# A change to a kernel

A Trainium2 kernel in Tile for eight cores. Each change is traced through the code before it is run; then its result is given, and at the end why.

## The inputs

From the reference program:

~~~python
kernel_name = 'mk_flamingo_gated_d2_seqx_r4_683667'
~~~

The reference program's inputs, by name, type and shape, before any split over the cores:

~~~text
x: bfloat16 [8, 256, 256]
ctx_1024: bfloat16 [8, 256, 256]
g_xattn: bfloat16 [2]
g_ffn: bfloat16 [2]
L0_ffn_gate_w: bfloat16 [32, 256]
L0_ffn_gate_bias: bfloat16 [32]
L0_ffn_w_gate: bfloat16 [32, 128, 256]
L0_ffn_w_up: bfloat16 [32, 128, 256]
L0_ffn_w_down: bfloat16 [32, 256, 128]
L0_ffn_sh_gate: bfloat16 [256, 256]
L0_ffn_sh_up: bfloat16 [256, 256]
L0_ffn_sh_down: bfloat16 [256, 256]
L1_xattn_Wq: bfloat16 [256, 256]
L1_xattn_bq: bfloat16 [256]
L1_xattn_Wk: bfloat16 [256, 256]
L1_xattn_bk: bfloat16 [256]
L1_xattn_Wv: bfloat16 [256, 256]
L1_xattn_bv: bfloat16 [256]
L1_xattn_Wo: bfloat16 [256, 256]
L1_xattn_bo: bfloat16 [256]
L1_ffn_gate_w: bfloat16 [2, 256]
L1_ffn_w1: bfloat16 [2, 256, 1024]
L1_ffn_b1: bfloat16 [2, 1024]
L1_ffn_w2: bfloat16 [2, 1024, 256]
L1_ffn_b2: bfloat16 [2, 256]
L1_ffn_sw1: bfloat16 [256, 1024]
L1_ffn_sb1: bfloat16 [1024]
L1_ffn_sw2: bfloat16 [1024, 256]
L1_ffn_sb2: bfloat16 [256]
~~~

## The kernel

This version passes the check below.

~~~python
import numpy as np
import ml_dtypes
from concourse import mybir, bass
BF = mybir.dt.bfloat16
F32 = mybir.dt.float32
ACTF = mybir.ActivationFunctionType
ALU = mybir.AluOpType
AX = mybir.AxisListType
NEG = -1.0e30
I32 = mybir.dt.int32
RSQ_MAGIC = float(0x5F3759DF - (1 << 22))
GROUPS = [list(range(8))]
def input_shard_spec():
    r = ("core_a", "core_b", "hbm")
    return {
        "x": (r, None, None),
        "ctx_1024": (r, None, None),
        "L0_ffn_w_gate": (r, None, None),
        "L0_ffn_w_up": (r, None, None),
        "L0_ffn_w_down": (r, None, None),
    }
def _constants():
    i = np.arange(128)
    ident = np.eye(128)
    d = i[None, :] - i[:, None]
    t0 = np.where(d >= 0, 0.9 ** np.clip(d, 0, None), 0.0)
    t1 = 0.9 ** (d + 128.0)
    b = lambda a: a.astype(np.float32).astype(ml_dtypes.bfloat16)
    t0h, t1h = b(t0), b(t1)
    t0l, t1l = b(t0 - t0h.astype(np.float64)), b(t1 - t1h.astype(np.float64))
    k = np.arange(192)
    m0 = np.where(np.abs(i[:, None] - k[None]) <= 64, 0.0, NEG)
    m1 = np.where(np.abs(64 + i[:, None] - k[None]) <= 64, 0.0, NEG)
    mt = np.where(np.abs(d) <= 64, 0.0, NEG)
    j = np.arange(64)
    mb = np.concatenate([np.where(j[:, None] <= j[None], 0.0, NEG), np.where(j[None] <= j[:, None], 0.0, NEG)], 0)
    parts = [t0h, t0l, t1h, t1l, ident, m0, m1, mt, mb]
    out = np.concatenate([b(np.asarray(p, dtype=np.float32)) for p in parts], 1)
    offs, o = [], 0
    for p in parts:
        offs.append((o, o + p.shape[1]))
        o += p.shape[1]
    return out, offs
def kernel(tc, ins, outs):
    ET = mybir.EngineType
    with tc.manual_schedule(engines={ET.PE, ET.Activation, ET.DVE, ET.SP}):
        _body(tc, ins, outs)
def _body(tc, ins, outs):
    nc = tc.nc
    V, S, P, T, D = nc.vector, nc.scalar, nc.gpsimd, nc.tensor, nc.sync
    out = outs[0]
    cst_np, offs = _constants()
    cst_d = nc.inline_tensor(cst_np, name="cst")
    with (
        tc.sbuf_pool(name="keep", bufs=1) as kp,
        tc.sbuf_pool(name="work", bufs=2) as wp,
        tc.sbuf_pool(name="moe", bufs=6) as mp,
        tc.psum_pool(name="psg", bufs=3) as pg,
        tc.psum_pool(name="psa", bufs=4) as pa,
        tc.psum_pool(name="pso", bufs=1) as po,
    ):
        def gbank(dt=F32, name="g"):
            return pg.tile([128, 512 if dt == F32 else 1024], dt, name=name, tag="g")
        def abank(dt=F32, name="a"):
            return pa.tile([128, 512 if dt == F32 else 1024], dt, name=name, tag="a")
        def obank(dt=F32, name="o"):
            return po.tile([128, 512 if dt == F32 else 1024], dt, name=name, tag="o")
        def K(shape, dt, name):
            return kp.tile(shape, dt, name=name)
        def cp(eng, o, i):
            if eng is S:
                S.copy(o, i)
            else:
                eng.tensor_copy(o, i)
        def mm(o, l, r, start, stop):
            T.matmul(o, l, r, start=start, stop=stop, skip_group_check=True)
        x_sb = K([128, 2, 256], BF, "x_sb")
        c_sb = K([128, 2, 256], BF, "c_sb")
        cst = K([128, cst_np.shape[1]], BF, "cst_sb")
        gw = K([32, 256], BF, "gw")
        nT = offs[4][1]
        D.dma_start(out=x_sb[:], in_=ins["x"][0].rearrange("(a p) f -> p a f", p=128))
        D.dma_start(out=c_sb[:], in_=ins["ctx_1024"][0].rearrange("(a p) f -> p a f", p=128))
        D.dma_start(out=cst[:, 0:nT], in_=cst_d[:, 0:nT])
        C = [cst[:, a:b] for a, b in offs]
        t0h, t0l, t1h, t1l, ident, mS0, mS1, mT, mB = C
        gts = K([128, 4], F32, "gts")
        graw = K([128, 4], BF, "graw")
        P.dma_start(out=graw[:, 0:2], in_=ins["g_xattn"][:].partition_broadcast(128))
        P.dma_start(out=graw[:, 2:4], in_=ins["g_ffn"][:].partition_broadcast(128))
        gbias = K([128, 32], BF, "gbias")
        P.dma_start(out=gbias[:], in_=ins["L0_ffn_gate_bias"][:].partition_broadcast(128))
        D.dma_start(out=gw[:], in_=ins["L0_ffn_gate_w"][:, :])
        weg = K([128, 4, 256], BF, "weg")
        weu = K([128, 4, 256], BF, "weu")
        wed = K([128, 4, 256], BF, "wed")
        D.dma_start(out=weg[:], in_=ins["L0_ffn_w_gate"].rearrange("e i h -> i e h"))
        D.dma_start(out=weu[:], in_=ins["L0_ffn_w_up"].rearrange("e i h -> i e h"))
        D.dma_start(out=wed[:], in_=ins["L0_ffn_w_down"].rearrange("e (p a) i -> p e (a i)", a=2))
        shg = K([128, 2, 256], BF, "shg")
        shu = K([128, 2, 256], BF, "shu")
        shd = K([128, 2, 256], BF, "shd")
        wk = K([128, 2, 256], BF, "wk")
        wv = K([128, 2, 256], BF, "wv")
        wq = K([128, 2, 256], BF, "wq")
        wo = K([128, 2, 256], BF, "wo")
        for t_, n_ in ((shg, "L0_ffn_sh_gate"), (shu, "L0_ffn_sh_up"), (shd, "L0_ffn_sh_down"),
                       (wk, "L1_xattn_Wk"), (wv, "L1_xattn_Wv"), (wq, "L1_xattn_Wq"), (wo, "L1_xattn_Wo")):
            D.dma_start(out=t_[:], in_=ins[n_].rearrange("(a p) f -> p a f", p=128))
        brow = K([8, 4, 32], BF, "brow")
        P.memset(brow[:].rearrange("r j d -> r (j d)"), 0.0)
        D.dma_start(out=brow[0:4, :, 0:16], in_=ins["L1_xattn_bq"].rearrange("(s j d) -> s j d", s=4, j=4))
        D.dma_start(out=brow[4:8, :, 0:16], in_=ins["L1_xattn_bk"].rearrange("(s j d) -> s j d", s=4, j=4))
        bvo = K([1, 2, 256], BF, "bvo")
        D.dma_start(out=bvo[0:1, 0, :], in_=ins["L1_xattn_bv"][:].unsqueeze(0))
        D.dma_start(out=bvo[0:1, 1, :], in_=ins["L1_xattn_bo"][:].unsqueeze(0))
        D.dma_start(out=cst[:, nT:], in_=cst_d[:, nT:])
        gw1b = K([128, 2, 256], BF, "gw1b")
        D.dma_start(out=gw1b[:].rearrange("p a f -> p (a f)"), in_=ins["L1_ffn_gate_w"].rearrange("a f -> (a f)").partition_broadcast(128))
        ones = K([128, 512], BF, "ones")
        V.memset(ones[:], 1.0)
        identf = K([128, 128], F32, "identf")
        wkT = K([128, 2, 4, 4, 32], BF, "wkT")
        wqT = K([128, 2, 4, 4, 32], BF, "wqT")
        vv = K([128, 2, 16, 17], BF, "vv")
        mpad = K([128, 2, 4, 128], BF, "mpad")
        P.tensor_copy(identf[:], ident)
        P.memset(wkT[:].rearrange("p c s j d -> p (c s j d)"), 0.0)
        P.memset(wqT[:].rearrange("p c s j d -> p (c s j d)"), 0.0)
        P.memset(vv[:].rearrange("p a h d -> p (a h d)"), 1.0)
        P.memset(mpad[:].rearrange("p a s c -> p (a s c)"), 0.0)
        w1 = K([128, 3, 2, 1024], BF, "w1")
        w2 = K([128, 24, 256], BF, "w2")
        b1r = K([24, 128], BF, "b1r")
        b2r = K([3, 256], BF, "b2r")
        def load_ffn(gate, first):
            if first:
                D.dma_start(out=b1r[0:16, :], in_=ins["L1_ffn_b1"].rearrange("e (k p) -> (e k) p", p=128))
                D.dma_start(out=b1r[16:24, :], in_=ins["L1_ffn_sb1"].rearrange("(k p) -> k p", p=128))
                D.dma_start(out=b2r[0:2, :], in_=ins["L1_ffn_b2"][:, :])
                D.dma_start(out=b2r[2:3, :], in_=ins["L1_ffn_sb2"][:].unsqueeze(0))
            for e in ((2,) if first else (0, 1)):
                P.tensor_copy(w1[0:1, e, 0, 0:1], gate)
                P.tensor_copy(w2[0:1, 8 * e, 0:1], gate)
                w1d = ins["L1_ffn_sw1"] if e == 2 else ins["L1_ffn_w1"][e]
                w2d = ins["L1_ffn_sw2"] if e == 2 else ins["L1_ffn_w2"][e]
                D.dma_start(out=w1[:, e], in_=w1d.rearrange("(c p) h -> p c h", p=128))
                D.dma_start(out=w2[:, 8 * e:8 * e + 8], in_=w2d.rearrange("(k p) f -> p k f", p=128))
        def rsqrt(rs, var, name):
            vh = wp.tile([128, 1], F32, name="vh_" + name)
            na = wp.tile([128, 1], F32, name="na_" + name)
            V.tensor_scalar(vh[:], var, 1e-5, 0.5, ALU.add, ALU.mult)
            yield
            V.tensor_scalar(rs.bitcast(I32), vh[:].bitcast(I32), -0.5, RSQ_MAGIC, ALU.mult, ALU.add)
            yield
            for _ in range(2):
                V.scalar_tensor_tensor(na[:], rs, vh[:], rs, ALU.mult, ALU.mult)
                yield
                V.scalar_tensor_tensor(rs, na[:], 1.5, rs, ALU.subtract, ALU.mult)
                yield
        def rsqrt_act(rs, var):
            S.activation(rs, var, ACTF.Ln, bias=eps[:])
            S.activation(rs, rs, ACTF.Exp, scale=-0.5)
        def run(g, n=1000):
            for _ in range(n):
                if next(g, "end") == "end":
                    return False
            return True
        def robin(*gs):
            gs = list(gs)
            while gs:
                gs = [g for g in gs if run(g, 1)]
        eps = K([128, 1], F32, "eps")
        V.memset(eps[:], 1e-5)
        wps = obank(name="warm")
        for _ in range(5):
            mm(wps[:], ones[:, 0:128], ones[:], True, True)
        csq = K([128, 2, 256], F32, "csq")
        chi = K([128, 2, 256], BF, "chi")
        clo = K([128, 2, 256], BF, "clo")
        for a in range(2):
            S.activation(csq[:, a, :], c_sb[:, a, :], ACTF.Square)
        S.activation(gts[:], graw[:], ACTF.Tanh)
        tgx0, tgx1, tgf0, tgf1 = (gts[:, k:k + 1] for k in range(4))
        x1 = K([128, 2, 256], F32, "x1")
        hln = K([128, 2, 256], F32, "hln")
        hhi = K([128, 2, 2, 128], BF, "hhi")
        hlo = K([128, 2, 2, 128], BF, "hlo")
        mva = K([128, 2, 2], F32, "mv_a")
        rsa = K([128, 2], F32, "rs_a")
        Rps = [abank(name="Rps"), abank(name="Rps")]
        def xstats(tt):
            st = wp.tile([128, 6], F32, name="st_a")
            V.bn_stats(st[:], x_sb[:, tt, :])
            yield
            V.bn_aggr(mva[:, tt, :], st[:])
            yield
            rs = rsa[:, tt:tt + 1]
            yield from rsqrt(rs, mva[:, tt, 1:2], "a")
            V.tensor_tensor(rs, rs, tgx0, ALU.mult)
            yield
        def csplit():
            for a in range(2):
                yield
                V.tensor_tensor(chi[:, a, :], c_sb[:, a, :], c_sb[:, a, :], ALU.mult)
            for a in range(2):
                yield
                V.tensor_tensor(clo[:, a, :], csq[:, a, :], chi[:, a, :], ALU.subtract)
        robin(xstats(0), xstats(1), csplit())
        for n, (m, c_) in enumerate(((t0h, chi), (t0l, chi), (t0h, clo))):
            mm(Rps[0][:, 0:256], m, c_[:, 0, :], n == 0, n == 2)
        for n, (m, c_, a) in enumerate(((t1h, chi, 0), (t1l, chi, 0), (t0h, chi, 1), (t0l, chi, 1), (t1h, clo, 0), (t0h, clo, 1))):
            mm(Rps[1][:, 0:256], m, c_[:, a, :], n == 0, n == 5)
        def ln0(tt):
            if tt:
                yield
                yield
            tmp = wp.tile([128, 256], F32, name="tmpA")
            V.scalar_tensor_tensor(tmp[:], x_sb[:, tt, :], mva[:, tt, 0:1], Rps[tt][:, 0:256], ALU.subtract, ALU.mult)
            yield
            V.scalar_tensor_tensor(x1[:, tt, :], tmp[:], rsa[:, tt:tt + 1], x_sb[:, tt, :], ALU.mult, ALU.add)
            yield
            st = wp.tile([128, 6], F32, name="st_b")
            mv = wp.tile([128, 2], F32, name="mv_b")
            rs = wp.tile([128, 1], F32, name="rs_b")
            V.bn_stats(st[:], x1[:, tt, :])
            yield
            V.bn_aggr(mv[:], st[:])
            yield
            yield from rsqrt(rs[:], mv[:, 1:2], "b")
            V.tensor_scalar(hln[:, tt, :], x1[:, tt, :], mv[:, 0:1], rs[:], ALU.subtract, ALU.mult)
        robin(ln0(0), ln0(1))
        gwT = K([128, 2, 32], BF, "gwT")
        ps = obank(BF, name="gwtp")
        for c in range(2):
            T.transpose(ps[:, c * 32:(c + 1) * 32], gw[:, c * 128:(c + 1) * 128], ident[:32, :32])
        S.copy(gwT[:].rearrange("p c e -> p (c e)"), ps[:, 0:64])
        shgT = K([128, 2, 256], BF, "shgT")
        shuT = K([128, 2, 256], BF, "shuT")
        shdT = K([128, 2, 256], BF, "shdT")
        wvT = K([128, 2, 256], BF, "wvT")
        woT = K([128, 2, 256], BF, "woT")
        wegT = K([128, 4, 2, 128], BF, "wegT")
        weuT = K([128, 4, 2, 128], BF, "weuT")
        wedT = K([128, 4, 256], BF, "wedT")
        def e_t(src, dst, e2, eng, bk):
            ps = bk(BF, name="wtp")
            for ee in range(2):
                for c in range(2):
                    T.transpose(ps[:, (ee * 2 + c) * 128:(ee * 2 + c + 1) * 128], src[:, e2 * 2 + ee, c * 128:(c + 1) * 128], ident)
            cp(eng, dst[:, e2 * 2:e2 * 2 + 2].rearrange("p e c i -> p (e c i)"), ps[:, 0:512])
        def d_t(e2, eng, bk):
            ps = bk(BF, name="wtp")
            for ee in range(2):
                for a in range(2):
                    T.transpose(ps[:, (ee * 2 + a) * 128:(ee * 2 + a + 1) * 128], wed[:, e2 * 2 + ee, a * 128:(a + 1) * 128], ident)
            for ee in range(2):
                cp(eng, wedT[:, e2 * 2 + ee, :].rearrange("i (p a) -> i a p", a=2), ps[:, ee * 256:(ee + 1) * 256].rearrange("i (a p) -> i a p", a=2))
        def sq_t(src, dst, eng, bk):
            ps = bk(BF, name="wtp")
            for c in range(2):
                for o in range(2):
                    T.transpose(ps[:, c * 256 + o * 128:c * 256 + (o + 1) * 128], src[:, o, c * 128:(c + 1) * 128], ident)
            cp(eng, dst[:].rearrange("p c o -> p (c o)"), ps[:, 0:512])
        def sq_tp(src, dst, scale, bk):
            ps = bk(BF, name="wtp")
            for c in range(2):
                for o in range(2):
                    T.transpose(ps[:, c * 256 + o * 128:c * 256 + (o + 1) * 128], src[:, o, c * 128:(c + 1) * 128], ident)
            for c in range(2):
                S.activation(dst[:, c, :, :, 0:16], ps[:, c * 256:(c + 1) * 256].rearrange("p (s j d) -> p s j d", s=4, j=4), ACTF.Copy, scale=scale)
        e_t(weg, wegT, 0, S, gbank)
        e_t(weg, wegT, 1, S, gbank)
        e_t(weu, weuT, 0, S, gbank)
        e_t(weu, weuT, 1, S, gbank)
        def h_t(tt):
            tps = abank(name="tps")
            for c in range(2):
                T.transpose(tps[:, c * 128:(c + 1) * 128], hln[:, tt, c * 128:(c + 1) * 128], identf[:])
            S.copy(hhi[:, tt].rearrange("p c t -> p (c t)"), tps[:, 0:256])
            V.tensor_tensor(hlo[:, tt].rearrange("p c t -> p (c t)"), tps[:, 0:256], hhi[:, tt].rearrange("p c t -> p (c t)"), ALU.subtract)
        d_t(0, S, gbank)
        d_t(1, S, gbank)
        sq_t(shg, shgT, S, gbank)
        h_t(0)
        sq_t(shu, shuT, S, gbank)
        sq_t(shd, shdT, S, gbank)
        h_t(1)
        every = K([128, 2, 8, 2, 128], BF, "every")
        with tc.collective(replica_groups=GROUPS, shared_outs=[every[:]], sems=2) as cc:
            incs = [cc.remote_dma_broadcast_einops(
                every[:, tt].rearrange("p r c t -> p r (c t)"), hhi[:, tt].rearrange("p c t -> p (c t)"),
                remote_sem=cc.sems[tt], repeat="R p f -> S p R f") for tt in range(2)]
            for tt in range(2):
                cc.wait_inc(cc.sems[tt], incs[tt], acquire=[every[:, tt]])
        lg = obank(name="lg")
        n = 0
        for tt in range(2):
            for c in range(2):
                for hh in (hhi, hlo):
                    mm(lg[:, tt * 32:(tt + 1) * 32], hh[:, tt, c, :], gwT[:, c, :], n == 0, n == 7)
                    n += 1
        ex = wp.tile([128, 2, 32], F32, name="ex")
        S.activation(ex[:].rearrange("p a e -> p (a e)"), lg[:, 0:64], ACTF.Exp, scale=-1.0)
        S.preload_act_table_set("silu_and_others")
        load_ffn(every[0:1, 1, 7, 1, 0:1], True)
        comb = K([128, 2, 32], F32, "comb")
        def router():
            sc0 = wp.tile([128, 2, 32], F32, name="sc0")
            V.tensor_scalar(ex[:], ex[:], 1.0, None, ALU.add)
            yield
            V.reciprocal(sc0[:], ex[:])
            yield
            sc = wp.tile([128, 2, 32], F32, name="sc")
            V.tensor_tensor(sc[:], sc0[:], gbias[:].unsqueeze(1).to_broadcast([128, 2, 32]), ALU.add)
            yield
            s4 = sc[:].rearrange("p a (g k) -> p (a g) k", k=4)
            mx = wp.tile([128, 16, 2], F32, name="mx")
            mn = wp.tile([128, 16, 2], F32, name="mn")
            V.tensor_tensor(mx[:], s4[:, :, 0:2], s4[:, :, 2:4], ALU.max)
            V.tensor_tensor(mn[:], s4[:, :, 0:2], s4[:, :, 2:4], ALU.min)
            yield
            t1_ = wp.tile([128, 16], F32, name="t1_")
            t2_ = wp.tile([128, 16], F32, name="t2_")
            t3_ = wp.tile([128, 16], F32, name="t3_")
            V.tensor_tensor(t1_[:], mx[:, :, 0], mx[:, :, 1], ALU.max)
            V.tensor_tensor(t2_[:], mx[:, :, 0], mx[:, :, 1], ALU.min)
            V.tensor_tensor(t3_[:], mn[:, :, 0], mn[:, :, 1], ALU.max)
            yield
            V.tensor_tensor(t2_[:], t2_[:], t3_[:], ALU.max)
            yield
            gsx = wp.tile([128, 2, 12], F32, name="gsx")
            V.memset(gsx[:, :, 8:12], 1.0e30)
            V.tensor_tensor(gsx[:, :, 0:8], t1_[:].rearrange("p (a g) -> p a g", a=2), t2_[:].rearrange("p (a g) -> p a g", a=2), ALU.add)
            yield
            def pick(tt):
                v8 = wp.tile([128, 8], F32, name="v8")
                rep = wp.tile([128, 12], F32, name="rep")
                V.max(v8[:], gsx[:, tt, :])
                yield
                V.match_replace(rep[:], v8[:], gsx[:, tt, :], NEG)
                yield
                msk = wp.tile([128, 8, 4], F32, name="msk")
                V.scalar_tensor_tensor(msk[:], rep[:, 0:8].unsqueeze(2).to_broadcast([128, 8, 4]), NEG, sc[:, tt, :].rearrange("p (g k) -> p g k", k=4), ALU.is_equal, ALU.mult)
                yield
                mskf = msk[:].rearrange("p g k -> p (g k)")
                w8 = wp.tile([128, 8], F32, name="w8")
                rep2 = wp.tile([128, 32], F32, name="rep2")
                V.max(w8[:], mskf)
                yield
                V.match_replace(rep2[:], w8[:], mskf, NEG)
                yield
                ssum = wp.tile([128, 1], F32, name="ssum")
                selw = wp.tile([128, 32], F32, name="selw")
                V.scalar_tensor_tensor(selw[:], rep2[:], NEG, sc0[:, tt, :], ALU.is_equal, ALU.mult, accum_out=ssum[:])
                yield
                V.tensor_scalar(ssum[:], ssum[:], 1e-20, None, ALU.add)
                yield
                V.reciprocal(ssum[:], ssum[:])
                yield
                V.tensor_scalar(comb[:, tt, :], selw[:], ssum[:], 2.5, ALU.mult, ALU.mult)
            p0, p1 = pick(0), pick(1)
            more = True
            while more:
                more = run(p0, 1)
                more = run(p1, 1) or more
                yield
        cps = obank(name="cps")
        combT = K([32, 2, 128], BF, "combT")
        call = nc.dram_tensor("call", [2, 4, 8, 128], BF)
        cb = K([128, 2, 4, 8, 128], BF, "cb")
        def comb_exchange():
            for tt in range(2):
                T.transpose(cps[0:32, tt * 128:(tt + 1) * 128], comb[:, tt, :], identf[:])
            S.copy(combT[:].rearrange("e a t -> e (a t)"), cps[0:32, 0:256])
            with tc.collective(replica_groups=GROUPS, shared_outs=[call[:, :, :, :]], sems=1) as cc:
                inc = 0
                for tt in range(2):
                    inc += cc.remote_dma_broadcast_einops(
                        call[tt], combT[:, tt, :], remote_sem=cc.sems[0], rearrange="R (S e) t -> S e R t")
                cc.wait_inc(cc.sems[0], inc, acquire=[call[:, :, :, :]])
            for tt in range(2):
                for e in range(0, 4, 2):
                    D.dma_start(out=cb[:, tt, e:e + 2].rearrange("p e r t -> p (e r t)"),
                                in_=call[tt, e:e + 2].rearrange("e r t -> (e r t)").partition_broadcast(128))
            load_ffn(cb[0:1, 1, 3, 0, 0:1], False)
        ssg = mp.tile([128, 512], BF, name="ssg")
        sact = K([128, 2, 256], BF, "sact")
        cT = K([128, 2, 256], BF, "cT")
        bqk = K([128, 8], F32, "bqk")
        nrow = K([128, 1], F32, "nrow")
        kT = K([128, 4, 256], BF, "kT")
        x1s = K([128, 2, 256], F32, "x1s")
        def prep():
            gps, ups = abank(name="sgp"), abank(name="sup")
            for w_, ps in ((shgT, gps), (shuT, ups)):
                for m in range(2):
                    for c in range(2):
                        mm(ps[:, m * 256:(m + 1) * 256], w_[:, c, m * 128:(m + 1) * 128], hhi[:, :, c, :], m == 0 and c == 0, m == 1 and c == 1)
            S.activation(ssg[:], gps[:], ACTF.Silu)
            yield
            V.tensor_tensor(sact[:].rearrange("p m t -> p (m t)"), ssg[:], ups[:], ALU.mult)
            sq_tp(wk, wkT, 1.0, abank)
            yield
            sq_t(c_sb, cT, S, abank)
            ps = abank(BF, name="btp")
            T.transpose(ps[:, 0:8], brow[:].rearrange("r j d -> r (j d)"), ident[:8, :8])
            V.tensor_reduce(nrow[:], ident.rearrange("p (j d) -> p j d", d=32)[:, :, 16:17], AX.XY, ALU.add, negate=True)
            V.tensor_copy(bqk[:], ps[:, 0:8])
            yield
            sq_t(wv, wvT, S, abank)
            V.tensor_scalar(bqk[:, 0:4], bqk[:, 0:4], 0.25, None, ALU.mult)
            V.tensor_scalar(bqk[:, 4:8], bqk[:, 4:8], nrow[:], None, ALU.add)
            yield
            for s2 in range(2):
                ps = abank(name="kps")
                for s_ in range(2):
                    for c in range(2):
                        mm(ps[:, s_ * 256:(s_ + 1) * 256], wkT[:, c, s2 * 2 + s_].rearrange("p j d -> p (j d)"), cT[:, c, :], s_ == 0 and c == 0, s_ == 1 and c == 1)
                for s_ in range(2):
                    S.activation(kT[:, s2 * 2 + s_, :], ps[:, s_ * 256:(s_ + 1) * 256], ACTF.Identity, bias=bqk[:, 4 + 2 * s2 + s_:5 + 2 * s2 + s_])
                yield
            ps = abank(name="vps")
            for s_ in range(2):
                mm(ps[:, s_ * 256:(s_ + 1) * 256], ones[0:1, 0:128], bvo[0:1, 0, :], s_ == 0, False)
                for c in range(2):
                    mm(ps[:, s_ * 256:(s_ + 1) * 256], cT[:, c, s_ * 128:(s_ + 1) * 128], wvT[:, c, :], False, s_ == 1 and c == 1)
            S.copy(vv[:, :, :, 0:16], ps[:].rearrange("p (a h d) -> p a h d", a=2, d=16))
            yield
            sq_tp(wq, wqT, 0.25, abank)
            yield
            sq_t(wo, woT, S, abank)
            yield
            sps = abank(name="sps")
            for tt in range(2):
                for m in range(2):
                    mm(sps[:, tt * 256:(tt + 1) * 256], sact[:, m, tt * 128:(tt + 1) * 128], shdT[:, m, :], tt == 0 and m == 0, tt == 1 and m == 1)
            V.scalar_tensor_tensor(x1s[:].rearrange("p a f -> p (a f)"), sps[:], tgf0, x1[:].rearrange("p a f -> p (a f)"), ALU.mult, ALU.add)
            yield
        send = K([128, 2, 8, 256], BF, "send")
        part = K([128, 2, 8, 256], BF, "part")
        a1s = {}
        obs = {}
        def gu(tt, u):
            q, e = u // 4, u % 4
            GU = gbank(name="GU")
            hr = every[:, tt, 2 * q:2 * q + 2]
            for half, w_ in ((0, wegT), (1, weuT)):
                for c in range(2):
                    mm(GU[:, half * 256:half * 256 + 256], w_[:, e, c, :], hr[:, :, c, :], half == 0 and c == 0, half == 1 and c == 1)
            sg = mp.tile([128, 256], BF, name="sg")
            a1 = mp.tile([128, 256], BF, name="a1", bufs=26)
            S.activation(sg[:], GU[:, 0:256], ACTF.Silu)
            V.tensor_tensor(a1[:], sg[:], GU[:, 256:512], ALU.mult)
            a1s[tt, u] = a1
        a2s = {}
        def scale(tt, u):
            q, e = u // 4, u % 4
            a2 = mp.tile([128, 256], BF, name="a2")
            V.tensor_tensor(a2[:], a1s[tt, u][:], cb[:, tt, e, 2 * q:2 * q + 2, :].rearrange("p r t -> p (r t)"), ALU.mult)
            a2s[tt, u] = a2
        def down(tt, u, ev):
            q, e = u // 4, u % 4
            if e == 0:
                obs[tt, q] = obank()
            ob, a2 = obs[tt, q], a2s[tt, u]
            for r in range(2):
                mm(ob[:, r * 256:(r + 1) * 256], a2[:, r * 128:(r + 1) * 128], wedT[:, e, :], e == 0 and r == 0, e == 3 and r == 1)
            if e == 3:
                cp(ev(q), send[:, tt, 2 * q:2 * q + 2, :].rearrange("p r f -> p (r f)"), ob[:])
        def exchange(tt):
            with tc.collective(replica_groups=GROUPS, shared_outs=[part[:, tt]], sems=1) as cc:
                inc = cc.remote_dma_broadcast_einops(part[:, tt], send[:, tt], remote_sem=cc.sems[0], rearrange="R p S f -> S p R f")
                cc.wait_inc(cc.sems[0], inc, acquire=[part[:, tt]])
        osend = K([128, 2, 256], BF, "osend")
        oall = K([128, 2, 8, 256], BF, "oall")
        x2s, q2s, x3s, yTs = {}, {}, {}, {}
        lock = [None]
        def layer1(tt, engs):
            ps = gbank(name="red")
            for r in range(8):
                mm(ps[:, 0:256], ident, part[:, tt, r, :], r == 0, r == 7)
            yield 1.3
            x2 = wp.tile([128, 256], F32, name="x2")
            V.scalar_tensor_tensor(x2[:], ps[:, 0:256], tgf0, x1s[:, tt, :], ALU.mult, ALU.add)
            st = wp.tile([128, 6], F32, name="st_c")
            mv = wp.tile([128, 2], F32, name="mv_c")
            rs = wp.tile([128, 1], F32, name="rs_c")
            V.bn_stats(st[:], x2[:])
            V.bn_aggr(mv[:], st[:])
            mS = mS1 if tt else mS0
            k0 = 64 * tt
            sbk = {}
            def smask(r, j):
                sbk[r, j] = abank(name="S")
                mm(sbk[r, j][:, 0:384].rearrange("p (s k) -> p s k", s=2), ident, mS.unsqueeze(1).to_broadcast([128, 2, 192]), True, False)
            def claim():
                if lock[0] is None:
                    lock[0] = tt
                    for j in range(4):
                        smask(0, j)
                return lock[0] == tt
            claim()
            yield 1.0
            rsqrt_act(rs[:], mv[:, 1:2])
            yield 0.7
            xn = wp.tile([128, 256], BF, name="xn")
            V.tensor_scalar(xn[:], x2[:], mv[:, 0:1], rs[:], ALU.subtract, ALU.mult)
            yield 0.45
            ps = gbank(BF, name="xtp")
            for c in range(2):
                T.transpose(ps[:, c * 128:(c + 1) * 128], xn[:, c * 128:(c + 1) * 128], ident)
            xnT = wp.tile([128, 2, 128], BF, name="xnT")
            S.copy(xnT[:].rearrange("p c t -> p (c t)"), ps[:, 0:256])
            yield 0.8
            qps = gbank(name="qps")
            for s_ in range(4):
                for c in range(2):
                    mm(qps[:, s_ * 128:(s_ + 1) * 128], wqT[:, c, s_].rearrange("p j d -> p (j d)"), xnT[:, c, :], s_ == 0 and c == 0, s_ == 3 and c == 1)
            yield 0.7
            q1 = wp.tile([128, 4, 128], BF, name="q1")
            bq_b = bqk[:, 0:4].unsqueeze(2).to_broadcast([128, 4, 128])
            V.tensor_tensor(q1[:], qps[:].rearrange("p (s t) -> p s t", s=4), bq_b, ALU.add)
            yield 0.75
            def smm(r, j, s_):
                mm(sbk[r, j][:, s_ * 192:(s_ + 1) * 192], q1[32 * j:32 * j + 32, r * 2 + s_, :], kT[32 * j:32 * j + 32, r * 2 + s_, k0:k0 + 192], False, s_ == 1)
            while lock[0] != tt and not claim():
                yield None
            for s_ in range(2):
                for j in range(4):
                    smm(0, j, s_)
            yield 0.5
            for r in range(2):
                for j in range(4):
                    V.tensor_reduce(mpad[:, tt, r * 2:r * 2 + 2, 32 * j + 16], sbk[r, j][:, 0:384].rearrange("p (s k) -> p s k", s=2), AX.X, ALU.max)
                    yield 0.47
                    if r == 0:
                        smask(1, j)
                        for s_ in range(2):
                            smm(1, j, s_)
            mps = gbank(name="mps")
            for s_ in range(4):
                mm(mps[:, s_ * 128:(s_ + 1) * 128], mpad[:, tt, s_, :], ident, s_ == 0, s_ == 3)
            sak = []
            for j in range(4):
                sak.append(abank(name="SA"))
                mm(sak[j][:].rearrange("p (s k) -> p s k", s=4), ident, mT.unsqueeze(1).to_broadcast([128, 4, 128]), True, False)
            yield 0.5
            q2 = wp.tile([128, 4, 128], BF, name="q2")
            V.tensor_tensor(q2[:], q1[:], mps[:].rearrange("p (s t) -> p s t", s=4), ALU.add)
            yield 0.8
            pA = wp.tile([128, 4, 4, 128], BF, name="pA")
            pB = wp.tile([128, 4, 4, 64], BF, name="pB")
            for s_ in range(4):
                for j in range(4):
                    mm(sak[j][:, s_ * 128:(s_ + 1) * 128], kT[32 * j:32 * j + 32, s_, 128 * tt:128 * tt + 128], q2[32 * j:32 * j + 32, s_, :], False, s_ == 3)
            yield 0.5
            kb0, q0, pb = (128, 64, 0) if tt == 0 else (64, 0, 64)
            sbb = []
            for j in range(4):
                S.activation(pA[:, j].rearrange("p s q -> p (s q)"), sak[j][:], ACTF.Exp)
                yield 0.48
                sbb.append(abank(name="SB"))
                mm(sbb[j][pb:pb + 64, 0:256].rearrange("p (s k) -> p s k", s=4), ident[pb:pb + 64, pb:pb + 64], mB[pb:pb + 64, :].unsqueeze(1).to_broadcast([64, 4, 64]), True, False)
                for s_ in range(4):
                    mm(sbb[j][pb:pb + 64, s_ * 64:(s_ + 1) * 64], kT[32 * j:32 * j + 32, s_, kb0:kb0 + 64], q2[32 * j:32 * j + 32, s_, q0:q0 + 64], False, s_ == 3)
            lock[0] = None
            pv = gbank(name="pv")
            pv3 = pv[:, 0:272].rearrange("p (h d) -> p h d", d=17)
            for n in range(16):
                h = (n % 4) * 4 + n // 4
                mm(pv3[:, h, :], pA[:, h % 4, h // 4, :], vv[:, tt, h, :], n == 0, False)
            for j in range(4):
                S.activation(pB[pb:pb + 64, j].rearrange("p s q -> p (s q)"), sbb[j][pb:pb + 64, 0:256], ACTF.Exp)
                yield 0.26
            for n in range(16):
                h = (n % 4) * 4 + n // 4
                mm(pv3[q0:q0 + 64, h, :], pB[pb:pb + 64, h % 4, h // 4, :], vv[pb:pb + 64, 1 - tt, h, :], False, n == 15)
            yield 0.7
            rec = wp.tile([128, 16, 1], F32, name="rec")
            V.reciprocal(rec[:], pv3[:, :, 16:17])
            cx = wp.tile([128, 16, 16], BF, name="cx")
            V.tensor_tensor(cx[:], pv3[:, :, 0:16], rec[:].to_broadcast([128, 16, 16]), ALU.mult)
            yield 0.8
            ps = gbank(BF, name="cxtp")
            for c in range(2):
                T.transpose(ps[:, c * 128:(c + 1) * 128], cx[:].rearrange("p h d -> p (h d)")[:, c * 128:(c + 1) * 128], ident)
            cxT = wp.tile([128, 2, 128], BF, name="cxT")
            S.copy(cxT[:].rearrange("p c t -> p (c t)"), ps[:, 0:256])
            yield 0.8
            ps = gbank(name="aps")
            mm(ps[:, 0:256], ones[0:1, 0:128], bvo[0:1, 1, :], True, False)
            for c in range(2):
                mm(ps[:, 0:256], cxT[:, c, :], woT[:, c, :], False, c == 1)
            yield 0.6
            x3 = wp.tile([128, 256], F32, name="x3")
            x3s[tt] = x3
            V.scalar_tensor_tensor(x3[:], ps[:, 0:256], tgx1, x2[:], ALU.mult, ALU.add)
            st = wp.tile([128, 6], F32, name="st_d")
            mv = wp.tile([128, 2], F32, name="mv_d")
            rs = wp.tile([128, 1], F32, name="rs_d")
            V.bn_stats(st[:], x3[:])
            V.bn_aggr(mv[:], st[:])
            yield 1.0
            rsqrt_act(rs[:], mv[:, 1:2])
            junk = wp.tile([128, 256], F32, name="junk")
            sd = wp.tile([128, 1], F32, name="sd")
            V.scalar_tensor_tensor(junk[:], x3[:], mv[:, 0:1], gwd[:], ALU.subtract, ALU.mult, accum_out=sd[:])
            yield 0.7
            r0 = wp.tile([128, 1], F32, name="r0")
            y = wp.tile([128, 2, 256], BF, name="y")
            V.tensor_scalar(y[:, 1, :], x3[:], mv[:, 0:1], rs[:], ALU.subtract, ALU.mult)
            V.tensor_scalar(r0[:], sd[:], 0.0, rs[:], ALU.is_ge, ALU.mult)
            V.tensor_scalar(y[:, 0, :], x3[:], mv[:, 0:1], r0[:], ALU.subtract, ALU.mult)
            yield 0.5
            yT = wp.tile([128, 3, 2, 128], BF, name="yT")
            yTs[tt] = yT
            for w_, dst in ((1, 2), (0, 0)):
                ps = gbank(BF, name="ytp")
                for c in range(2):
                    T.transpose(ps[:, c * 128:(c + 1) * 128], y[:, w_, c * 128:(c + 1) * 128], ident)
                cp(S if w_ else V, yT[:, dst].rearrange("p c t -> p (c t)"), ps[:, 0:256])
            V.tensor_tensor(yT[:, 1], yT[:, 2], yT[:, 0], ALU.subtract)
            yield 0.8
            yield from ffn(tt, engs)
        def ffn(tt, engs):
            yT = yTs[tt]
            fo = obank(name="fo")
            mm(fo[:, 0:256], ones[0:3, 0:128], b2r[:], True, False)
            order = (4, 5, 0, 1, 2, 3)
            hds = []
            def f2(i):
                for k in range(4):
                    mm(fo[:, 0:256], hds[i][:, k, :], w2[:, order[i] * 4 + k, :], False, i == 5 and k == 3)
            for i, g in enumerate(order):
                ps = gbank(name="hid")
                hd = wp.tile([128, 4, 128], BF, name="hd", tag="hd", bufs=6)
                hds.append(hd)
                for k in range(4):
                    kk = g * 4 + k
                    e, col = kk // 8, (kk % 8) * 128
                    for c in range(2):
                        mm(ps[:, k * 128:(k + 1) * 128], w1[:, e, c, col:col + 128], yT[:, e, c, :], k == 0 and c == 0, k == 3 and c == 1)
                for k in range(4):
                    kk = g * 4 + k
                    if engs[k] == "S":
                        S.activation(hd[:, k, :], ps[:, k * 128:(k + 1) * 128], ACTF.Relu, bias=b1c[:, kk:kk + 1])
                    else:
                        V.tensor_scalar(hd[:, k, :], ps[:, k * 128:(k + 1) * 128], b1c[:, kk:kk + 1], 0.0, ALU.add, ALU.max)
                if i >= 2:
                    f2(i - 2)
                yield 0.9
            f2(4)
            f2(5)
            V.scalar_tensor_tensor(osend[:, tt, :], fo[:, 0:256], tgf1, x3s[tt][:], ALU.mult, ALU.add)
            with tc.collective(replica_groups=GROUPS, shared_outs=[oall[:, tt]], sems=1) as cc:
                inc = cc.remote_dma_broadcast_einops(oall[:, tt], osend[:, tt, :], remote_sem=cc.sems[0], repeat="R p f -> S p R f")
                cc.wait_inc(cc.sems[0], inc, acquire=[oall[:, tt]])
            D.dma_start(out=out[:, tt * 128:(tt + 1) * 128, :].rearrange("r p f -> p r f"), in_=oall[:, tt])
            yield 0.1
        gwd = K([128, 256], F32, "gwd")
        P.tensor_tensor(gwd[:], gw1b[:, 0, :], gw1b[:, 1, :], ALU.subtract)
        b1c = K([128, 24], F32, "b1c")
        R, lp = router(), prep()
        run(lp, 1)
        exchanged = False
        for u in range(22):
            gu(u // 16, u % 16)
            if not run(R, 2) and not exchanged:
                exchanged = True
                comb_exchange()
            run(lp, 1)
        run(lp)
        scale(0, 0)
        scale(0, 1)
        for u in range(16):
            if u + 2 < 16:
                scale(0, u + 2)
            down(0, u, lambda q: V if q % 2 else S)
            if u % 4 == 3:
                gu(1, 6 + u // 2 - 1)
                gu(1, 6 + u // 2)
        exchange(0)
        gu(1, 14)
        gu(1, 15)
        S.preload_act_table_set("natural_log_exp_and_others")
        ps = abank(BF, name="b1tp")
        T.transpose(ps[:, 0:24], b1r[:], ident[:24, :24])
        V.tensor_copy(b1c[:], ps[:, 0:24])
        scale(1, 0)
        scale(1, 1)
        for u in range(16):
            if u + 2 < 16:
                scale(1, u + 2)
            down(1, u, lambda q: V if q % 2 else S)
        exchange(1)
        streams = [[0.0, layer1(0, "SSVS")], [4.0, layer1(1, "SVSV")]]
        while streams:
            st_ = min(streams, key=lambda z: z[0])
            d = next(st_[1], "end")
            if d == "end":
                streams.remove(st_)
            elif d is None:
                st_[0] = min(z[0] for z in streams if z is not st_) + 0.01
            else:
                st_[0] += d
~~~

## The check

Each version is built for the chip and then run in the instruction-level simulator with its race detector on. The run must end, and the outputs must be finite and agree with the reference within bounds. A version can fail by a data race, a semaphore race, a deadlock, NaN or inf, wrong values, a read of memory that it has not written, or a refusal by the build. The simulator fills memory that was never written with NaN and refuses most reads of bytes that still belong to an earlier tile. Tile gives a tile its slot at its first write; tiles of one tag take their slots in the order in which the code first writes them, while other ready work may be reordered; a deadlock over slots is found when the kernel is built.

## Change 1, to the kernel above

~~~diff
--- before.py
+++ after.py
@@ -462,7 +462,7 @@
         def down(tt, u, ev):
             q, e = u // 4, u % 4
             if e == 0:
-                obs[tt, q] = obank()
+                obs[tt, q] = abank()
             ob, a2 = obs[tt, q], a2s[tt, u]
             for r in range(2):
                 mm(ob[:, r * 256:(r + 1) * 256], a2[:, r * 128:(r + 1) * 128], wedT[:, e, :], e == 0 and r == 0, e == 3 and r == 1)
@@ -476,6 +476,10 @@
         oall = K([128, 2, 8, 256], BF, "oall")
         x2s, q2s, x3s, yTs = {}, {}, {}, {}
         lock = [None]
+        tail = obank(name="tail")
+        def fill(n=1):
+            for _ in range(n):
+                mm(tail[:, 256:512], ident, ones[:, 0:256], False, False)
         def layer1(tt, engs):
             ps = gbank(name="red")
             for r in range(8):
@@ -491,6 +495,7 @@
             mS = mS1 if tt else mS0
             k0 = 64 * tt
             sbk = {}
+            sak = []
             def smask(r, j):
                 sbk[r, j] = abank(name="S")
                 mm(sbk[r, j][:, 0:384].rearrange("p (s k) -> p s k", s=2), ident, mS.unsqueeze(1).to_broadcast([128, 2, 192]), True, False)
@@ -536,15 +541,17 @@
                     yield 0.47
                     if r == 0:
                         smask(1, j)
-                        for s_ in range(2):
-                            smm(1, j, s_)
+                        if j % 2:
+                            for s_ in range(2):
+                                smm(1, j - 1, s_)
+                                smm(1, j, s_)
+                    else:
+                        sak.append(abank(name="SA"))
+                        mm(sak[j][:].rearrange("p (s k) -> p s k", s=4), ident, mT.unsqueeze(1).to_broadcast([128, 4, 128]), True, False)
+                        fill()
             mps = gbank(name="mps")
             for s_ in range(4):
                 mm(mps[:, s_ * 128:(s_ + 1) * 128], mpad[:, tt, s_, :], ident, s_ == 0, s_ == 3)
-            sak = []
-            for j in range(4):
-                sak.append(abank(name="SA"))
-                mm(sak[j][:].rearrange("p (s k) -> p s k", s=4), ident, mT.unsqueeze(1).to_broadcast([128, 4, 128]), True, False)
             yield 0.5
             q2 = wp.tile([128, 4, 128], BF, name="q2")
             V.tensor_tensor(q2[:], q1[:], mps[:].rearrange("p (s t) -> p s t", s=4), ALU.add)
@@ -625,7 +632,7 @@
             yield from ffn(tt, engs)
         def ffn(tt, engs):
             yT = yTs[tt]
-            fo = obank(name="fo")
+            fo = tail
             mm(fo[:, 0:256], ones[0:3, 0:128], b2r[:], True, False)
             order = (4, 5, 0, 1, 2, 3)
             hds = []
@@ -681,20 +688,25 @@
                 gu(1, 6 + u // 2 - 1)
                 gu(1, 6 + u // 2)
         exchange(0)
-        gu(1, 14)
-        gu(1, 15)
-        S.preload_act_table_set("natural_log_exp_and_others")
-        ps = abank(BF, name="b1tp")
-        T.transpose(ps[:, 0:24], b1r[:], ident[:24, :24])
-        V.tensor_copy(b1c[:], ps[:, 0:24])
-        scale(1, 0)
-        scale(1, 1)
-        for u in range(16):
-            if u + 2 < 16:
-                scale(1, u + 2)
-            down(1, u, lambda q: V if q % 2 else S)
-        exchange(1)
-        streams = [[0.0, layer1(0, "SSVS")], [4.0, layer1(1, "SVSV")]]
+        def rest():
+            gu(1, 14)
+            yield 0.5
+            gu(1, 15)
+            yield 0.5
+            S.preload_act_table_set("natural_log_exp_and_others")
+            ps = abank(BF, name="b1tp")
+            T.transpose(ps[:, 0:24], b1r[:], ident[:24, :24])
+            V.tensor_copy(b1c[:], ps[:, 0:24])
+            scale(1, 0)
+            scale(1, 1)
+            for u in range(16):
+                if u + 2 < 16:
+                    scale(1, u + 2)
+                down(1, u, lambda q: V if q % 2 else S)
+                yield 0.3
+            exchange(1)
+            yield 0.1
+        streams = [[0.0, rest()], [4.0, layer1(0, "SSVS")], [10.0, layer1(1, "SVSV")]]
         while streams:
             st_ = min(streams, key=lambda z: z[0])
             d = next(st_[1], "end")
@@ -704,3 +716,5 @@
                 st_[0] = min(z[0] for z in streams if z is not st_) + 0.01
             else:
                 st_[0] += d
+                if st_[0] > 7:
+                    fill()
~~~

### Trace

1. Hunks in order.
   - (a) `down` takes its accumulator from `abank()` (tag "a", bufs=4) instead of `obank()`.
   - (b) New `tail = obank(name="tail")` (tag "o", bufs=1) and `fill`, which issues `mm(tail[:, 256:512], ident, ones[:, 0:256], False, False)`.
   - (c) `sak = []` moves up in `layer1`.
   - (d) The `smm(1, ...)` calls are paired on odd j, and the `SA` banks are taken one by one inside the r=1 reduce loop, each followed by a `fill()`.
   - (e) `fo = tail` in `ffn`.
   - (f) The tt=1 tail of the expert work becomes a generator `rest()`, interleaved with the layer1 streams that start at 4.0 and 10.0.
   - (g) The driver calls `fill()` once a stream's clock passes 7.

2. Legality of `fill`. The operands are ident [128,128] and ones [128,256], both bf16 in SBUF, and the output is 256 fp32 columns, half of one 2 KiB bank. `ones` is set by `V.memset(ones[:], 1.0)` and ident by the `cst` DMA. Nothing here is illegal.

3. Does `fill` with start False add onto stale or NaN data? Earlier users of the single "o" slot are warm, gwtp, lg and cps. `lg` starts with `n == 0` on 128 partitions, and the Trainium skill's PSUM page says that such a matmul clears the bits of the whole 2 KiB bank over the quadrants written. lg writes columns 0:64 only, and cps columns 0:256 only. So columns 256:512 have clear bits at the first `fill`, which overwrites with 1.0; later fills add 1.0. These columns are never read. This closes on the `n == 0` flag of lg.

4. Can `fill` disturb the `fo` group in columns 0:256 of the same bank? `fill` has no start flag, so it clears nothing. The start of `mm(fo[:, 0:256], ones[0:3, 0:128], b2r[:], True, False)` clears bits over the bank, and the next fill merely overwrites its own columns. Against the VectorE read `V.scalar_tensor_tensor(osend[:, tt, :], fo[:, 0:256], ...)`, the tile is one tensor in one bank, and Tile orders two engines on the same bank of one tensor. No damage here.

5. Both halves now share `tail`. Could ffn(1) start inside ffn(0)? Take layer1's clock from its own start. The yields before the lock sum to 1.3+1.0+0.7+0.45+0.8+0.7+0.75 = 5.7. From there to `lock[0] = None` they sum to 0.5+3.76+0.5+0.8+0.5+1.92 = 7.98. From there to ffn they sum to 6.94, and ffn itself takes 5.4.
   Stream 0 starts at 4.0, so its lock clears at 17.68, ffn runs from 24.62, and `fo` is read at 30.02. Stream 1 starts at 10.0, reaches the lock at 15.7, and claims at about 17.69. Its ffn begins at about 32.61, after 30.02. The two groups do not overlap.

6. The reduce loop in (d). At r=0, j=0 the reduce of sbk[0,0] ends that bank's use, and `smask(1, 0)` takes its slot. At j=1, `smask(1, 1)` is followed by `smm(1, 0, ...)` and `smm(1, 1, ...)`; j=3 does 2 and 3. So all four r=1 banks are complete before their reduces. At r=1, `sak[j]` reuses the slot of sbk[1, j], just reduced. Taken alone, this holds four "a" slots at a time, which fits.

7. Now (a) with (f): who else holds "a" slots when layer1(0) claims four? Run `rest()` by clock. At 0.0 comes gu(1,14), and at 0.5 gu(1,15). At 1.0 come `b1tp`, the scales and down(1,0). After that, down(1,u) falls at 1.0 + 0.3u: u=12 at 4.6, u=13 at 4.9, u=14 at 5.2, u=15 at 5.5. `exchange(1)` falls at 5.8.
   layer1(0) runs its first part (`red`) at 4.0 and yields 1.3, so its second part runs at 5.3. The driver picks `min(streams, key=lambda z: z[0])`, so at 5.3 layer1(0) goes before rest at 5.5.

8. What does that part write? `lock[0] is None`, so `claim()` runs `for j in range(4): smask(0, j)`, and each call takes a fresh `abank(name="S")` and writes it by a matmul. At this point `obs[1, 3] = abank()` has been written at u=12, 13 and 14. Its last matmuls come at u=15, and its only reader, `cp(ev(q), send[...], ob[:])`, comes under `if e == 3`, also at u=15. Both are coded after the claim.

9. Count tag "a": obs[1,3] holds one slot, and S(0,0), S(0,1) and S(0,2) take the other three once obs[1,0..2] are evacuated. S(0,3) finds no slot. Could one of the first three S banks free up? Each is released only after its `V.tensor_reduce`, which follows the smm matmuls, and those are coded several yields later, behind smask(0,3) on TensorE. Can obs[1,3] free up? It needs down(1,15) on TensorE and then the VectorE copy.

10. Could down(1,15) move ahead of smask(0,3)? Its a2 was scaled at u=13, so its data is ready. But the body runs under `tc.manual_schedule(engines={ET.PE, ET.Activation, ET.DVE, ET.SP})`, and PE is in that set, so its issue order is taken to be the code's. The implementation of that call is not printed. The lock in the code exists for just this purpose: it keeps another stream from taking these four banks out of order. `rest()` never consults `lock`. With PE in code order, smask(0,3) waits on obs[1,3], whose last matmuls sit behind it in the same queue.

11. Floating-point sums do not alter the interleaving: 5.2 < 5.3 < 5.5 leaves 0.1 or more on each side. The lock is also free at that time, since layer1(1) does not start until 10.0.

12. Remaining places. `b1c` is written at 1.0 in rest, before ffn reads it. `part[:, 1]` is sent at 5.8, and layer1(1) reads it from 10.0. The driver's `fill` follows layer1 steps only, because rest ends at 5.9. In the first down loop, the tt=0 obs banks are closed before the next opens, with only "g" banks between them, so nothing blocks there.

13. Weighing: the accumulation, the shared `tail` and the SA rotation all hold. The slot cycle at the claim is fixed by the printed clocks: five live "a" tiles against four slots, with the release behind the waiter on PE. The forecast is a deadlock over slots, found at build. The one doubt is whether the builder may reorder PE work.

Verdict before the run: it deadlocks (chance of passing: 7 in 100).

### Result

The version deadlocked.

~~~text
concourse.bass_interp.DeadlockException: Deadlock detected!
Tile S_1001 (needed by I-1002, InstMatmult from kernel.py::76) is waiting for a slot of tag 'a' of pool 'psa' (bufs=4); all of that tag's slots are held by S_995, S_997, S_999, a_979.
If the tiles on a line above must be live at the same time, raise bufs= for their tag or give some of them another tag.
Core 0, ins I-1003, InstMatmult from kernel.py::76 deadlocked waiting for instruction I-1002, InstMatmult from kernel.py::76 to start in instruction I-1003
Core 0, ins I-1004, InstMatmult from kernel.py::76 deadlocked waiting for instruction I-1003, InstMatmult from kernel.py::76 to start in instruction I-1004
Core 0, ins I-1005, InstTensorCopy from kernel.py::74 deadlocked waiting for instruction I-1004, InstMatmult from kernel.py::76 to complete in instruction I-1005
Core 0, ins I-1005, InstTensorCopy from kernel.py::74 deadlocked waiting for instruction I-1003, InstMatmult from kernel.py::76 to complete in instruction I-1005
Core 0, ins I-1008, InstRemoteDMABroadcastHostgenTriggerAnt from kernel.py::473 deadlocked waiting for instruction I-1005, InstTensorCopy from kernel.py::74 to complete in instruction I-1008
Core 0, ins I-1009, InstRemoteWaitInc from kernel.py::474 deadlocked waiting for instruction I-1008, InstRemoteDMABroadcastHostgenTriggerAnt from kernel.py::473 to complete in instruction I-1009
Core 0, ins I-1013, InstTensorScalarPtr from kernel.py::513 deadlocked waiting for instruction I-1005, InstTensorCopy from kernel.py::74 to start in instruction I-1013
Core 0, ins I-1016, InstMatmult from kernel.py::517 deadlocked waiting for instruction I-1013, InstTensorScalarPtr from kernel.py::513 to complete in instruction I-1016
Core 0, ins I-1016, InstMatmult from kernels/tile_own_f014
~~~

## Trying a fix

Steps 8 to 10 found it: S_995, S_997, S_999 are the first claim tiles, a_979 is obs[1, 3], and S_1001 waits at I-1002 ahead of I-1003 and I-1004, whose copy I-1005 frees a_979. A repair must make `rest()` honour `lock`; the message is cut.

~~~diff
--- before.py
+++ after.py
@@ -690,4 +690,5 @@
         exchange(0)
         def rest():
+            lock[0] = "rest"
             gu(1, 14)
             yield 0.5
@@ -705,4 +706,5 @@
                 down(1, u, lambda q: V if q % 2 else S)
                 yield 0.3
+            lock[0] = None
             exchange(1)
             yield 0.1
~~~

At 5.3 `claim()` finds the lock taken. `rest()` releases it at 5.8, and layer1(0) claims at 9.7, before its first `smm` and before layer1(1) starts at 10.0. The four masks then wait only on tiles whose releases are coded earlier. No clock moves, so the two uses of `tail` stay apart. The remaining risk is how the simulator takes `fill`, with no start flag on columns that this tile never started, which the deadlock could have hidden. Chance of passing: 84 in 100.

The patched version passed the check.

The run confirms that holding `lock` through `rest()` cures the slot cycle for the check; the patched version was not run on a chip. It did not test `fill` or the shared `tail` alone. The patch gives up layer1(0)'s mask writes at 5.3, now at 9.7. "A repair must make `rest()` honour `lock`" is too strong: taking the tt=1 accumulators from a tag with a free slot would also do.

## Why change 1 failed

Deciding rule, from the code and the deadlock message: a tile's slot must not depend on instructions queued behind its waiter on the same engine.

In the passing kernel two things protected these lines: `obank()` kept the accumulators out of tag "a", and every `down(1, u)` was coded before the first layer1 stream started. Change 1 removed both.

On a chip. The build stops while the instructions are being ordered, so no program exists and nothing reaches a chip.

The trace in hindsight. The forecast was right, by the true cause. Steps 7 to 9 decided it: their clocks recount correctly, and so does the count of five live tiles against four slots. Step 5's sums (5.7, 7.98, 6.94, 5.4) also recount.

Step 10 rested on the unprinted `manual_schedule`, taking PE order to be code order; the message has I-1003 waiting for I-1002 to start, which settles that for these instructions. Its account of the lock's purpose is an inference.

The closures on `fill`, the shared `tail` and the SA rotation were not tested by the failing build; the patched version keeps those lines and passes the check. No second fault showed.

To carry over. When a change interleaves generator streams and moves an accumulator into a tag that another stream claims whole, run the driver's clocks by hand. Count that tag's live tiles at the claim, and see whether the releasing instructions stand behind the waiter on the same engine. Where a lock guards the tag, check that each stream takes it, or is otherwise coded ahead of the claim, for as long as its tiles of that tag still need work on the claiming engine before they can be released.
